# A change to a kernel

A Trainium2 kernel in raw Bass. Each change is traced through the code before it is run; then its result is given, and at the end why.

## The inputs

From the reference program:

~~~python
kernel_name = 'mk_macaron_d4_jaxref_r8_4f9ed2'
~~~

The reference program's inputs, by name, type and shape:

~~~text
L0_attn_x: float32 [4, 256, 256]
L0_attn_w_qkv: float32 [256, 768]
L0_attn_w_out: float32 [256, 256]
L0_attn_ln_scale: float32 [16]
L0_attn_ln_bias: float32 [16]
L0_ffn_lut: float32 [16]
L0_ffn_gate_idx: int32 [688, 256]
L0_ffn_up_idx: int32 [688, 256]
L0_ffn_down_idx: int32 [256, 688]
L1_attn_freqs: float32 [256, 32, 2]
L1_attn_wq_w: float32 [2048, 256]
L1_attn_wq_b: float32 [2048]
L1_attn_wkv_a_w: float32 [64, 256]
L1_attn_wkv_b_w: float32 [4096, 64]
L1_attn_norm_w: float32 [64]
L1_attn_out_w: float32 [256, 2048]
L1_attn_out_b: float32 [256]
L1_ffn_W_router: float32 [256, 8]
L1_ffn_We_gate: float32 [8, 256, 176]
L1_ffn_We_up: float32 [8, 256, 176]
L1_ffn_We_down: float32 [8, 176, 256]
L1_ffn_Ws_gate: float32 [256, 352]
L1_ffn_Ws_up: float32 [256, 352]
L1_ffn_Ws_down: float32 [352, 256]
L2_attn_Wq: float32 [256, 2048]
L2_attn_Wk: float32 [256, 2048]
L2_attn_Wv: float32 [256, 2048]
L2_attn_Wa: float32 [256, 16]
L2_attn_ba: float32 [16]
L2_attn_Wb: float32 [256, 16]
L2_attn_bb: float32 [16]
L2_attn_Wg: float32 [256, 2048]
L2_attn_Wo: float32 [2048, 256]
L2_attn_qcw: float32 [2048, 4]
L2_attn_qcb: float32 [2048]
L2_attn_kcw: float32 [2048, 4]
L2_attn_kcb: float32 [2048]
L2_attn_vcw: float32 [2048, 4]
L2_attn_vcb: float32 [2048]
L2_attn_ln_w: float32 [128]
L2_attn_ln_b: float32 [128]
L2_ffn_gate_w: float32 [64, 256]
L2_ffn_gate_up_proj: float32 [64, 256, 192]
L2_ffn_down_proj: float32 [64, 96, 256]
L2_ffn_shared_gate_w: float32 [192, 256]
L2_ffn_shared_up_w: float32 [192, 256]
L2_ffn_shared_down_w: float32 [256, 192]
L3_attn_wq: float32 [256, 256]
L3_attn_wk: float32 [256, 64]
L3_attn_wv: float32 [256, 64]
L3_attn_wo: float32 [256, 256]
L3_attn_wiq: float32 [256, 16]
L3_attn_wik: float32 [256, 16]
L3_attn_cwa: float32 [16]
L3_attn_cwb: float32 [16]
L3_ffn_w_up_q: int32 [1024, 256]
L3_ffn_w_up_scale: float32 [1024, 4]
L3_ffn_b_up: float32 [1024]
L3_ffn_w_up_lora_a: float32 [256, 16]
L3_ffn_w_up_lora_b: float32 [16, 1024]
L3_ffn_w_down_q: int32 [256, 1024]
L3_ffn_w_down_scale: float32 [256, 16]
L3_ffn_b_down: float32 [256]
L3_ffn_w_down_lora_a: float32 [1024, 16]
L3_ffn_w_down_lora_b: float32 [16, 256]
~~~

## The kernel

This version passes the check below. Parts that the changes do not touch are left out, as marked.

~~~python
import math
from contextlib import ExitStack
import concourse.bass as bass
from concourse import mybir
ALU = mybir.AluOpType
ACT = mybir.ActivationFunctionType
F32 = mybir.dt.float32
I32 = mybir.dt.int32
U16 = mybir.dt.uint16
BF16 = mybir.dt.bfloat16
AX_X = mybir.AxisListType.X
AX_XY = mybir.AxisListType.XY
P = 128
BATCH, SEQ, D = 4, 256, 256
TOKENS = BATCH * SEQ
TILES = TOKENS // P
KC = D // P
HALF = 512
# ... lines 19 to 29 left out
        self.nc, self.name, self.ctx, self.sems = nc, name, ExitStack(), []
# ... lines 31 to 33 left out
    def sb(self, name, shape, dt=F32):
        return self.ctx.enter_context(self.nc.sbuf_tensor(f"{self.name}_{name}_{self.seen}", shape, dt))
    def ps(self, name, shape, dt=F32):
        return self.ctx.enter_context(self.nc.psum_tensor(f"{self.name}_{name}_{self.seen}", shape, dt))
    def sem(self, name):
        if Stage.over and len(Stage.over) + len(self.sems) >= COUNTED:
            self.nc.clear_and_free_semaphores(Stage.over)
            self.nc.all_engine_barrier()
            Stage.over = []
        s = self.nc.alloc_semaphore(f"{self.name}_{name}_{self.seen}")
        self.sems.append(s)
        return s
    def block(self):
        self.blocks = ExitStack()
        return self.blocks.enter_context(self.nc.Block())
# ... lines 49 to 55 left out
        def sb(name, shape, dt=F32):
            return ctx.enter_context(nc.sbuf_tensor(name, shape, dt))
        self.x = sb("x", [P, TILES, D])
        self.xnT = sb("xnT", [P, KC, TOKENS])
        self.ident = sb("ident", [P, P])
        self.ident_bf16 = sb("ident_bf16", [P, P], BF16)
        self.ones = sb("ones", [P, P])
        self.before = sb("before", [P, P])
        self.upto = sb("upto", [P, P])
        self.after = sb("after", [P, P])
# ... lines 66 to 86 left out
def norm_stage(nc, core, kept=None, prefetch=None):
# ... lines 88 to 99 left out
        turned = st.sem("turned")
        per_half = TILES // HALVES
        over, Stage.over = Stage.over, []
        block = st.block()
        if over:
            @block.gpsimd
            def _(pool):
                nc.clear_and_free_semaphores(over)
        if prefetch is not None:
            @block.sync
            def _(sp):
                prefetch(sp)
# ... lines 112 to 128 left out
        def _(act):
            act.wait_ge(mean_var_done, TILES)
            act.activation(sd[:], mean_var[:, :, 1], ACT.Sqrt, bias=core.norm_eps[:]).then_inc(sd_done, 1)
            for h in range(HALVES):
                act.wait_ge(turned, KC * per_half * (h + 1))
                act.copy(core.xnT[:, 0, h * HALF:(h + 1) * HALF], turn[:, 0, h, :])
        @block.tensor
        def _(pe):
            for i in range(WARM):
                pe.matmul(turn[:, i % KC, (i // KC) % HALVES, :], core.ident[:], core.zeros[:, 0:HALF],
                          start=True, stop=True)
            for t in range(TILES):
                pe.wait_ge(xn_ready, t + 1)
                for c in range(KC):
                    pe.transpose(turn[:, c, t // per_half, (t % per_half) * P:(t % per_half + 1) * P],
                                 xn[:, t, c * P:(c + 1) * P], core.ident[:]).then_inc(turned, 1)
# ... lines 145 to 184 left out
        block = st.block()
# ... lines 186 to 213 left out
        def _(act):
            for u in range(UNITS0):
                for h in range(HALVES):
                    act.wait_ge(up_done, 2 * u + h + 1)
                    if u > 0:
                        act.wait_ge(hidden_ready, 2 * (u - 1) + h + 1)
                    act.activation(gate[h][0:units.rows(u), :], units.gate_rows(u, banks(h)), ACT.Silu)\
                        .then_inc(silu_done, 1)
# ... lines 222 to 273 left out
        table = st.sb("table", [P, LUT])
# ... lines 275 to 317 left out
        block = st.block()
# ... lines 319 to 332 left out
        def _(sp):
            sp.dma_start(idx[:, 0, :], idx_in[0]).then_inc(idx_loaded[0], 16)
            for q, x_loaded in enumerate(core.x_loaded):
                sp.dma_start(core.x[:, 2 * q:2 * q + 2, :], x_in[:, 2 * q:2 * q + 2, :]).then_inc(x_loaded, 16)
            sp.dma_start(table[:], lut.partition_broadcast(P)).then_inc(table_loaded, 16)
            for u in range(1, UNITS0):
                sp.dma_start(idx[:, u, 0:units.width(u)], idx_in[u, :, 0:units.width(u)]).then_inc(idx_loaded[u], 16)
            sp.wait_ge(filled, 5)
            idle(sp)
# ... lines 342 to 586 left out
        def sb(tensor, shape):
            return ctx.enter_context(nc.sbuf_tensor(f"{name}_{tensor}", shape, F32))
# ... lines 589 to 593 left out
    def load(self, sp, qkv, angles, out):
        sp.dma_start(self.w_qkv[:], qkv.rearrange("(c p) n -> p c n", p=P)).then_inc(self.qkv_loaded, 16)
        sp.dma_start(self.angle[:], angles).then_inc(self.qkv_loaded, 16)
        sp.dma_start(self.w_out[:], out.rearrange("(c p) n -> p c n", p=P)).then_inc(self.out_loaded, 16)
class Asked:
    def __init__(self, nc, ctx, name, shapes):
        self.at = [ctx.enter_context(nc.sbuf_tensor(f"{name}_{tensor}", shape, F32)) for tensor, shape in shapes]
        self.loaded = nc.alloc_semaphore(f"{name}_loaded")
        self.all = 16 * len(shapes)
    def load(self, sp, *sources):
        for at, source in zip(self.at, sources):
            sp.dma_start(at[:], source).then_inc(self.loaded, 16)
# ... lines 606 to 608 left out
        w, angle, loaded = held.w_qkv, held.angle, held.qkv_loaded
# ... lines 610 to 614 left out
        projected = st.sem("projected")
# ... lines 616 to 619 left out
        turned = st.sem("turned")
        block = st.block()
# ... lines 622 to 649 left out
        def _(pool):
            pool.wait_ge(loaded, 32)
            for t in range(TILES):
                pool.wait_ge(raw_ready, t + 1)
                if t >= 2:
                    pool.wait_ge(turned, 2 * (t - 1))
                pool.tensor_tensor(by_sin[t % 2][:].rearrange("p (n j) -> p n j", j=HALF_HEAD),
                                   raw[t % 2][:].rearrange("p (n j) -> p n j", j=HALF_HEAD),
                                   factor(t, 1), ALU.mult).then_inc(sin_ready, 1)
# ... lines 659 to 679 left out
def turn_stage(nc, core, name, src, chunks, dst, affine=None):
    with Stage(nc, name) as st:
        banks = [st.ps(f"bank{b}", [P, 4, P]) for b in range(4)]
        turned = st.sem("turned")
        copied = [st.sem(f"copied{e}") for e in range(2)]
        block = st.block()
# ... lines 686 to 688 left out
        def _(pe):
            for t in range(TILES):
                if t >= 4:
                    pe.wait_ge(copied[t % 2], (t - 4) // 2 + 1)
                for c in range(chunks):
                    tr = pe.transpose(banks[t % 4][:, c, :], src[:, t, c * P:(c + 1) * P], core.ident[:])
                tr.then_inc(turned, 1)
# ... lines 696 to 721 left out
        w, loaded = held.w_out, held.out_loaded
        banks = [st.ps(f"bank{q}", [P, 2, D]) for q in range(4)]
        projected = st.sem("projected")
        block = st.block()
        @block.tensor
        def _(pe):
            pe.wait_ge(loaded, 16)
            for t in range(TILES):
                for c in range(KC):
                    mm = pe.matmul(banks[t // 2][:, t % 2, :], oT[:, c, t * P:(t + 1) * P], w[:, c, :],
                                   start=(c == 0), stop=(c == KC - 1))
                mm.then_inc(projected, 1)
        @block.vector
        def _(dve):
            for q in range(4):
                dve.wait_ge(projected, 2 * q + 2)
                dve.tensor_tensor(core.x[:, 2 * q:2 * q + 2, :], core.x[:, 2 * q:2 * q + 2, :],
                                  banks[q][:], ALU.add)
# ... lines 740 to 768 left out
        block = st.block()
# ... lines 770 to 872 left out
        def sb(name, shape):
            return ctx.enter_context(nc.sbuf_tensor(f"l0a_{name}", shape, F32))
# ... lines 875 to 900 left out
            summed = st.sem("summed")
            raw_ready = st.sem("raw_ready")
            turned = st.sem("turned")
# ... lines 904 to 965 left out
                def take(m):
                    act.wait_ge(summed, m + 1)
                    if m >= 2:
                        act.wait_ge(turned, m - 1)
                    act.copy(raw[m % 2][:], ps_o[:, 0:SEQ]).then_inc(raw_ready, 1)
# ... lines 971 to 1018 left out
        oT = sb("oT", [P, KC, TOKENS])
        turn_stage(nc, core, "l0_turn_o", o, KC, oT)
        project_stage(nc, core, "l0_project", oT, held)
class Held:
    def __init__(self, nc, ctx, name, t, layer, experts, units, f):
        def sb(tensor, shape):
            return ctx.enter_context(nc.sbuf_tensor(f"{name}_{tensor}", shape, F32))
# ... lines 1026 to 1031 left out
    def load(self, sp):
        t, layer = self.t, self.layer
        sp.dma_start(self.router[:], t[f"{layer}_router"].rearrange("(c p) n -> p c n", p=P)).then_inc(self.router_loaded, 16)
        sp.dma_start(self.shared_in[:], t[f"{layer}_shared_in_w"]).then_inc(self.shared_loaded, 16)
        sp.dma_start(self.shared_out[:], t[f"{layer}_shared_out_w"]).then_inc(self.shared_loaded, 16)
# ... lines 1037 to 1043 left out
def l1_experts_stage(nc, core, name, t, xn, rows, results, held, idle):
    E = EXPERTS1
# ... lines 1046 to 1059 left out
        ones = st.sb("ones", [P, E])
        spare = st.sb("spare", [P, 1])
# ... lines 1062 to 1104 left out
        table_ready = st.sem("table_ready")
        copied = st.sem("copied")
        rows_ready = st.sem("rows_ready")
        logits_ready = st.sem("logits_ready")
        step_done = st.sem("step_done")
        shifted = st.sem("shifted")
        exp_ready = st.sem("exp_ready")
# ... lines 1112 to 1132 left out
        stored = st.sem("stored")
        back_loaded = [st.sem(f"back_loaded{i}") for i in range(TILES)]
        back_added = st.sem("back_added")
        block = st.block()
# ... lines 1137 to 1415 left out
LATENT = 64
# ... lines 1417 to 1420 left out
class L1Folded:
    def __init__(self, nc, ctx):
        def sb(name, shape):
            return ctx.enter_context(nc.sbuf_tensor(f"l1f_{name}", shape, F32))
# ... lines 1425 to 1430 left out
    def load(self, sp, t):
        sp.dma_start(self.wa[:], t["l1_wkv_a"].rearrange("(c p) n -> p c n", p=P)).then_inc(self.latent_loaded, 16)
        sp.dma_start(self.gain[:], t["l1_norm_w"].partition_broadcast(P)).then_inc(self.latent_loaded, 16)
class L1Weights:
    def __init__(self, nc, ctx):
        def sb(name, shape):
            return ctx.enter_context(nc.sbuf_tensor(f"l1w_{name}", shape, F32))
# ... lines 1438 to 1445 left out
    def load(self, sp, t):
        sp.dma_start(self.columns[:], t["l1_columns"]).then_inc(self.small_loaded, 16)
        sp.dma_start(self.wk[:], t["l1_wk"]).then_inc(self.small_loaded, 16)
        sp.dma_start(self.wq[:], t["l1_wq"]).then_inc(self.wq_loaded, 16)
        sp.dma_start(self.wv[:], t["l1_wv"]).then_inc(self.wo_loaded, 16)
        sp.dma_start(self.wo[:], t["l1_wo"]).then_inc(self.wo_loaded, 16)
# ... lines 1452 to 1459 left out
        ps = st.ps("ps", [P, TILES, LATENT])
        turn = st.ps("turn", [P, HALVES, HALF])
        eps_ready = st.sem("eps_ready")
        projected = st.sem("projected")
# ... lines 1464 to 1466 left out
        step_done = st.sem("step_done")
        lat_ready = st.sem("lat_ready")
        turned = st.sem("turned")
        cleared = st.sem("cleared")
        block = st.block()
        @block.gpsimd
        def _(pool):
            pool.memset(eps[:], RMS_EPS).then_inc(eps_ready, 1)
            pool.memset(latT[:, 0, :], 0.0).then_inc(cleared, 1)
            pool.memset(latT[:, 1, :], 0.0).then_inc(cleared, 1)
# ... lines 1477 to 1522 left out
class WideProject:
    PARTS = 4
# ... lines 1525 to 1527 left out
        self.loaded = [nc.alloc_semaphore(f"wide_loaded{i}") for i in range(self.PARTS)]
    def load(self, sp, i, at):
        sp.dma_start(at[:].rearrange("p a c n -> p (a c n)").rearrange("p (h d) -> p h d", d=D),
                     self.weights[i * self.per:(i + 1) * self.per].rearrange("h p d -> p h d")).then_inc(self.loaded[i], 16)
def wide_project_stage(nc, core, name, oT, project, early, heads, l3):
    w_up, w_down, up_q, up_scale, up_a, up_b, down_q, down_scale, down_a, down_b = l3
    with Stage(nc, name) as st:
# ... lines 1535 to 1544 left out
        banks = [st.ps(f"bank{q}", [P, 2, D]) for q in range(4)]
        ranks = [st.ps(f"rank{i}", [P, HALF]) for i in range(4)]
        projected = st.sem("projected")
        taken = st.sem("taken")
# ... lines 1549 to 1555 left out
        block = st.block()
        per = project.per
        G = P // BLOCK3
# ... lines 1559 to 1630 left out
def l1_attention(nc, core, wt, b_out, idle):
# ... lines 1632 to 1634 left out
    with ExitStack() as ctx:
        def sb(name, shape):
            return ctx.enter_context(nc.sbuf_tensor(f"l1a_{name}", shape, F32))
# ... lines 1638 to 1640 left out
        oT = sb("oT", [P, PAIRS1, TOKENS])
        l1_latent_stage(nc, core, wt, lat, latT)
        with Stage(nc, "l1_heads") as st:
# ... lines 1644 to 1655 left out
            row = st.sb("row", [P, D])
# ... lines 1657 to 1664 left out
            turned = st.sem("turned")
            eT_ready = st.sem("eT_ready")
            summed = st.sem("summed")
# ... lines 1668 to 1674 left out
            PARTS = ((0, P), (P, 3 * P))
# ... lines 1676 to 1681 left out
            def _(sp):
                sp.dma_start(row[:], b_out.partition_broadcast(P)).then_inc(bias_loaded, 16)
                idle(sp)
# ... lines 1685 to 1700 left out
            def _(pe):
                def project(j):
                    if j > 0:
                        pe.wait_ge(q_ready, j)
                    for c in range(KC):
                        mm = pe.matmul(ps_q[:], q_fold[:, j // 2, c, :],
                                       core.xnT[:, c, (j % 2) * HALF:(j % 2 + 1) * HALF],
                                       start=(c == 0), stop=(c == KC - 1))
                    mm.then_inc(q_done, 1)
                def scores(n):
# ... lines 1711 to 1714 left out
                    for j, (lo, hi) in enumerate(PARTS):
                        for i in range(2):
                            rows = slice(i * LATENT, (i + 1) * LATENT)
# ... lines 1718 to 1730 left out
                def values(n):
# ... lines 1732 to 1735 left out
                    for k in range(2):
                        for i in range(2):
# ... lines 1738 to 1741 left out
                            if k == 1:
                                mm.then_inc(summed, 1)
# ... lines 1744 to 1782 left out
            def _(act):
                def take_q(j):
# ... lines 1785 to 1788 left out
                    act.activation(qT[p % 2][:, (j % 2) * HALF:(j % 2 + 1) * HALF], ps_q[:], ACT.Identity,
                                   bias=q_bias[:, p:p + 1]).then_inc(q_ready, 1)
                def exps(m):
                    n = m // 2
                    act.wait_ge(shift_ready, 2 * m + 2)
                    if m >= NE:
                        act.wait_ge(turned, m - NE + 1)
                    if n >= 4:
                        act.wait_ge(inverse_ready, n - 3)
                    for j, (lo, hi) in enumerate(PARTS):
                        at = 2 * j + m % 2
                        act.activation(e[m % NE][:, lo:hi], logit[m % 4][:, lo:hi], ACT.Exp,
                                       bias=shift[:, m % 4, j:j + 1], scale=-1.0,
                                       accum_out=total[:, n % 4, at:at + 1]).then_inc(exp_done, 1)
                def take_o(n):
                    p, b = n // BATCH, n % BATCH
                    act.wait_ge(summed, 2 * (n + 1))
                    act.copy(oT[:, p, b * SEQ:(b + 1) * SEQ], ps_o[:]).then_inc(o_copied, 1)
# ... lines 1807 to 1817 left out
            def _(dve):
# ... lines 1819 to 1828 left out
                def copy_eT(m):
                    dve.wait_ge(turned, m + 1)
                    if m >= 4:
                        dve.wait_ge(summed, 2 * (m // 2 - 1))
# ... lines 1833 to 1856 left out
HEADS2 = 16
DH2 = 128
TAPS = 4
# ... lines 1860 to 1958 stand in the diff
    order.update({f"b{c}{i}": [] for c in range(2) for i in range(3)})
# ... lines 1960 to 1984 left out
            order["b12"] += [("o", h)]
# ... lines 1986 to 1992 stand in the diff
    TOP, LOW = slice(0, WIDE), slice(WIDE, P)
# ... lines 1994 to 1998 left out
    S = range(SY)
    PAD = TAPS - 1
    Q, K, V, G = range(4)
# ... lines 2002 to 2004 left out
    with Stage(nc, "l2_heads") as st:
        row = st.sb("row", [P, BATCH, CHUNKS2, P])
# ... lines 2007 to 2030 left out
        o = st.sb("o", [P, TILES, DH2])
        on = st.sb("on", [P, TILES, DH2])
# ... lines 2033 to 2035 left out
        rstd = st.sb("rstd", [P, TILES])
# ... lines 2037 to 2042 stand in the diff
            if name[0] == "p":
                return name, ps_p[half if what == "k" else 0][:]
# ... lines 2045 to 2047 left out
        w_loaded = first_w.loaded
# ... lines 2049 to 2059 left out
        z_ready = [st.sem(f"z_ready{c}") for c in range(2)]
# ... lines 2061 to 2063 left out
        rstd_ready = st.sem("rstd_ready")
        eps_added = st.sem("eps_added")
# ... lines 2066 to 2072 stand in the diff
            return ap.rearrange("p (s c) d -> p c s d", c=CHUNKS2)[:, c]
        def m_first(c, s):
# ... lines 2075 to 2080 left out
        def first_and_eye(c, s, q):
            at, eye_at = s // 2 * PAIR + s % 2 * P + q.start, s // 2 * PAIR + 2 * P
            both = first_of[c][q, at:2 * eye_at - at].rearrange("p (a n) -> p a n", a=2)
# ... lines 2084 to 2099 left out
        def _(sp):
            def load_weights(p):
# ... lines 2102 to 2104 left out
                sp.dma_start(conv[b][:], conv_heads[p]).then_inc(w_loaded[b], 16)
                sp.dma_start(w[b][:], w_heads[p]).then_inc(w_loaded[b], 16)
            def load_row(p):
                if p >= 1:
                    sp.wait_ge(gap_ready, 4 * p)
# ... lines 2110 to 2115 stand in the diff
                    load_row(h + 1)
                if h + 2 < HEADS2:
                    load_weights(h + 2)
            for b in range(2):
                sp.wait_ge(filled["p0"], nth["p0", "g", HEADS2 - 2 + b])
                project_out.load(sp, b, w[b])
        @block.tensor
        def _(pe):
# ... lines 2124 to 2138 left out
            def project(p, which, what, half):
                for c in range(KC):
                    project_from(p, which, what, half, c)
            def level(n, c, h):
# ... lines 2143 to 2181 left out
            def corner(c, h):
                pe.wait_ge(read[f"b{c}0"], nth[f"b{c}0", "w64", h])
                pe.wait_ge(z_ready[c], h + 1)
# ... lines 2185 to 2189 left out
            def query_key(c, h):
                if c == 0:
                    pe.wait_ge(feat_ready[Q], h + 1)
# ... lines 2193 to 2202 left out
            def turn_values(c, h):
                if c == 1:
                    pe.wait_ge(feat_ready[V], h + 1)
# ... lines 2206 to 2208 left out
            def key_key(c, p):
                if c == 0:
                    pe.wait_ge(feat_ready[K], p + 1)
# ... lines 2212 to 2216 left out
            def turn_o(h, half):
                pe.wait_ge(on_ready, 2 * h + half + 1)
                begin(f"p{half}", "o", h)
                for j in range(4):
                    tr = pe.transpose(ps_p[half][:, j * P:(j + 1) * P], on[:, 4 * half + j, :], core.ident[:])
                tr.then_inc(filled[f"p{half}"], 1)
            def multiply(name, what, h, lhsT, rhs):
                begin(name, what, h)
# ... lines 2225 to 2234 stand in the diff
            level(1, 1, 0)
            for h in range(HEADS2):
# ... lines 2237 to 2239 left out
                level(2, 0, h)
# ... lines 2241 to 2289 left out
                multiply("b12", "qs", h, lambda s: cols(feat[Q][h % 2], 1, s), lambda s: state[:, s, :])
                if more:
                    project_from(p, G, "g", 1, 0)
                pe.wait_ge(read["b10"], nth["b10", "ks", h])
                pe.wait_ge(diagonal_ready[1], 2 * h + 2)
                pe.wait_ge(read["b11"], nth["b11", "corner", h])
# ... lines 2296 to 2305 stand in the diff
                if t % 2 == 0:
                    pe.wait_ge(read[EARLY_BANK[t // 2]], EARLY_READS[t // 2])
                for a in range(4):
                    if a == 0 and t == 0:
                        pe.wait_ge(gated, 4)
                    mm = pe.matmul(early_sum(t), oT[:, a, t * P:(t + 1) * P], first_part[:, a, :],
# ... lines 2312 to 2317 left out
        def _(act):
            def take(p, which, what, half):
# ... lines 2320 to 2323 left out
                act.wait_ge(filled[name], nth[name, what, p])
                src = bank_of.rearrange("p (s n) -> p s n", n=SEQ)
                act.copy(padded[which][:, 2 * half:2 * half + 2, PAD:], src)
                act.activation(taps[which][:, 2 * half:2 * half + 2, :], src, ACT.Identity,
                               bias=conv[b][:, which, TAPS:TAPS + 1],
                               scale=conv[b][:, which, TAPS - 1:TAPS]).then_inc(read[name], 1)
# ... lines 2330 to 2345 left out
            def exps(p, which):
                for c in range(2):
                    act.wait_ge(cut_ready[which], 2 * p + c + 1)
                    m = (e1, e2)[which][c]
                    if which == 0:
                        act.activation(flat(m[:]), flat(m[:]), ACT.Exp).then_inc(e_ready[0], 1)
                    else:
                        act.activation(flat(m[:]), flat(m[:]), ACT.Exp, bias=log_scale[:]).then_inc(e_ready[1], 1)
            def keep_z(c, h):
# ... lines 2355 to 2357 left out
                last.then_inc(z_ready[c], 1)
# ... lines 2359 to 2364 left out
            def take_corner(c, h):
                name = f"b{c}1"
                act.wait_ge(filled[name], nth[name, "corner", h])
                for side, half in enumerate(SIDES):
                    last = act.copy(Y[c][TOP, side::2, LOW], bank[c][1][half, side::2, 0:WIDE])
                last.then_inc(read[name], 1)
            def scaled(name, what, h, dst, c, column):
                act.wait_ge(filled[name], nth[name, what, h])
                for s in S:
                    last = act.activation(dst[:, s, :], tile_of_bank[name][:, s, :], ACT.Copy,
                                          scale=columns(h, column, c)[:, s:s + 1])
                last.then_inc(read[name], 1)
            def whole(name, what, h, dst):
                act.wait_ge(filled[name], nth[name, what, h])
                act.copy(flat(dst[:]), flat(tile_of_bank[name][:])).then_inc(read[name], 1)
            def shape_o(h, half):
                act.wait_ge(filled[f"p{half}"], nth[f"p{half}", "o", h])
                if h >= 1 and half == (1 if h < HEADS2 - 1 else 0):
# ... lines 2383 to 2401 stand in the diff
                    exps(p, 0)
                    act.wait_ge(w_loaded[p % 2], 32 * (p // 2 + 1))
                    take(p, K, "k", 0)
                if h >= 1:
                    silu(h, V)
# ... lines 2407 to 2422 left out
                if more:
                    take(p, V, "v", 0)
                if h >= 1:
                    shape_o(h - 1, 1)
# ... lines 2427 to 2434 stand in the diff
                whole("b01", "u", h, u[0])
                whole("b02", "state", h, state)
                if more:
                    silu(p, Q)
                scaled("b12", "qs", h, o_state, 1, FROM_START)
# ... lines 2440 to 2446 left out
        def _(dve):
# ... lines 2448 to 2473 left out
            def level(n, c, h):
# ... lines 2475 to 2479 left out
                before = eyes
                if n > 1:
                    dve.wait_ge(read[name], nth[name, f"m{n - 1}", h])
                    before = mz[c][:, :, 1, :]
# ... lines 2484 to 2497 left out
            def take_w(what, c, h):
                name = f"b{c}0"
                dve.wait_ge(filled[name], nth[name, what, h])
                if what == "w32":
                    dve.tensor_copy(w32[c][:], bank[c][0][:, :, 0:BK]).then_inc(read[name], 1)
                else:
                    dve.wait_ge(z_ready[c], h + 1)
# ... lines 2505 to 2522 left out
            def normalise(h, some):
# ... lines 2524 to 2527 left out
                for t in some:
                    last = dve.tensor_scalar(on[:, t, :], o[:, t, :], mean_var[:, t, 0:1], rstd[:, t:t + 1],
                                             ALU.subtract, ALU.mult)
                last.then_inc(on_ready, 1)
            def gate_o(h):
                for half in range(2):
                    dve.wait_ge(read[f"p{half}"], nth[f"p{half}", "o", h])
                    name = BANK_OF["g"][half]
# ... lines 2536 to 2541 stand in the diff
            for q in BLOCKS:
                for c in range(2):
                    for pair in range(2):
                        at = pair * PAIR + 2 * P
                        last = dve.tensor_copy(first_of[c][q, at:at + BK], core.ident[q, q])
                last.then_inc(constants_ready, 1)
            dve.wait_ge(constants_ready, 13)
# ... lines 2549 to 2554 stand in the diff
            for h in range(HEADS2):
                p, more, late = h + 1, h + 1 < HEADS2, h >= 1
                level(1, 0, h)
                level(1, 1, h)
                level(2, 0, h)
                level(2, 1, h)
# ... lines 2561 to 2621 left out
        def _(pool):
            def gaps(p, which):
                pool.wait_ge(row_loaded, 16 * (p + 1))
                for c in range(2):
# ... lines 2626 to 2633 left out
                    pool.tensor_tensor(m[:], a, b, ALU.subtract).then_inc(gap_ready, 1)
# ... lines 2635 to 2648 left out
            pool.memset(log_scale[:], float(-0.5 * math.log(DH2))).then_inc(constants_ready, 1)
            pool.memset(minus_half[:], -0.5).then_inc(constants_ready, 1)
# ... lines 2651 to 2656 stand in the diff
                if h + 1 < HEADS2:
                    gaps(h + 1, 0)
# ... lines 2659 to 2663 left out
class FirstHeads:
    def __init__(self, nc):
        self.loaded = [nc.alloc_semaphore(f"l2a_w_loaded{b}") for b in range(2)]
    def load(self, sp, conv, conv_heads, w, w_heads):
        for b in range(2):
            sp.dma_start(conv[b][:], conv_heads[b]).then_inc(self.loaded[b], 16)
            sp.dma_start(w[b][:], w_heads[b]).then_inc(self.loaded[b], 16)
def l2_attention(nc, core, rows, w_gates, b_gates, w_heads, conv_heads, ln_w, ln_b, w_out, l3):
    with ExitStack() as ctx:
        oT = ctx.enter_context(nc.sbuf_tensor("l2a_oT", [P, HEADS2, TOKENS], F32))
        w = [ctx.enter_context(nc.sbuf_tensor(f"l2a_w{b}", [P, 4, KC, DH2], F32)) for b in range(2)]
# ... lines 2675 to 2691 stand in the diff
    EG = HALF // S
    GROUPS = E // EG
    PAIRS = EG // 2
    SETS = 3
    PADS = 8 - TOP2
    UNKNOWN = float(4 * TOKENS)
    BOTH = (slice(0, S), slice(S, P))
    UNITS = HALVES * SHARED2
    with Stage(nc, name) as st:
# ... lines 2701 to 2722 left out
        row = st.sb("row", [P, GROUPS, PAIRS])
# ... lines 2724 to 2747 left out
        ROWS = P // PAIRS
# ... lines 2749 to 2754 left out
        table_ready = st.sem("table_ready")
# ... lines 2756 to 2759 left out
        step_done = st.sem("step_done")
# ... lines 2761 to 2786 left out
        stored = [st.sem(f"stored{b}") for b in range(2)]
# ... lines 2788 to 2792 left out
        block = st.block()
# ... lines 2794 to 2798 left out
        def _(sp):
# ... lines 2800 to 2812 left out
            for b in range(2):
                sp.wait_ge(stored[b], 16 * PAIRS * GROUPS // 2)
            rows = results.rearrange("(t p k) d -> t p k d", p=P, k=TOP2)
# ... lines 2816 to 2820 left out
        def _(pool):
# ... lines 2822 to 2831 left out
            def take(g, pairs=range(PAIRS)):
# ... lines 2833 to 3190 left out
def l1_ffn(nc, core, name, t, n, idle=None):
# ... lines 3192 to 3194 left out
        norm_stage(nc, core, xn, prefetch=held.load)
# ... lines 3196 to 3200 left out
        norm_stage(nc, core, xn, prefetch=held.load)
# ... lines 3202 to 3211 left out
def l3_ffn_stage(nc, core, name, w_up, w_down, b_up, b_down, idle=None, out=None):
    with Stage(nc, name) as st:
        bias = st.sb("bias", [P, CHUNKS3])
        row = st.sb("row", [P, D])
# ... lines 3216 to 3219 left out
        loaded = st.sem("loaded")
# ... lines 3221 to 3227 left out
        stored = st.sem("stored")
        block = st.block()
# ... lines 3230 to 3259 left out
        def _(act):
            act.wait_ge(loaded, 32)
            for f in range(CHUNKS3):
                act.wait_ge(up_done, HALVES * f + 1)
                act.activation(hidden[:, f, 0:HALF], ps_up[HALVES * f % NB][:], ACT.Relu,
                               bias=bias[:, f:f + 1]).then_inc(first_half, 1)
# ... lines 3266 to 3282 left out
def l3_attention(nc, core, held, asked):
    SCALE = 1.0 / float(HEAD) ** 0.5
    GROUP = P // HEAD
    with ExitStack() as ctx:
        def sb(name, shape):
            return ctx.enter_context(nc.sbuf_tensor(f"l3a_{name}", shape, F32))
# ... lines 3289 to 3291 left out
        oT = sb("oT", [P, KC, TOKENS])
        rope_qkv_stage(nc, core, "l3_qkv", held, HEADS + KV3, qk, KV3 * HEAD, lambda t: v[:, t, :, :])
        turn_stage(nc, core, "l3_turn", qk, KC, qT)
        with Stage(nc, "l3_heads") as st:
# ... lines 3296 to 3299 left out
            R = 2 * KV3
# ... lines 3301 to 3304 left out
            both = st.sb("both", [P, TILES, 2, KV3])
# ... lines 3306 to 3325 left out
            step_done = st.sem("step_done")
            shifted = st.sem("shifted")
            exp_ready = st.sem("exp_ready")
# ... lines 3329 to 3337 left out
            z_ready = st.sem("z_ready")
# ... lines 3339 to 3344 left out
            summed = st.sem("summed")
# ... lines 3346 to 3445 left out
            def _(pool):
                pool.wait_ge(asked.loaded, asked.all)
                pool.tensor_copy(diagonal[:].rearrange("p (h d) -> p h d", d=HEAD), across(rows[:], GROUP, HEAD))\
                    .then_inc(rows_turned, 1)
                for t in range(TILES):
                    pool.wait_ge(w_ready, 1)
                    pool.tensor_tensor(wide(vw[:, t, :]), repeated(v[:, t, :, :]), spread(t), ALU.mult)\
                        .then_inc(vw_ready, 1)
# ... lines 3454 to 3521 left out
def build(nc, t, out):
    with ExitStack() as ctx:
        core = Core(nc, ctx)
        folding = ctx.enter_context(ExitStack())
        folded = L1Folded(nc, folding)
        with nc.sbuf_tensor("l0_w", [P, UNITS0, IN0 + D], F32) as w:
# ... lines 3528 to 3556 left out
        asked = Asked(nc, ctx, "l3a_rows", (("taste", [P, 2, HEAD]), ("own", [P, P // HEAD]), ("inside", [P, 2, P])))
# ... lines 3558 to 3670 left out
    Stage.over = []
# ... lines 3672 to 3674 left out
~~~

## The check

Each version is built for the chip and then run in the instruction-level simulator with its race detector on. The run must end, and the outputs must be finite and agree with the reference within bounds. A version can fail by a data race, a semaphore race, a deadlock, NaN or inf, wrong values, a read of memory that it has not written, or a refusal by the build. The simulator fills memory that was never written with NaN and refuses most reads of bytes that still belong to an earlier tile.

## Change 1, to the kernel above

~~~diff
--- before.py
+++ after.py
@@ -1860,99 +1860,6 @@
 CHUNKS2 = SEQ // P
 LOG_BEFORE_B, LOG_UPTO, B, NEG_BG, TO_END, FROM_START = range(6)
 COLUMNS = 6
-def l2_decay_stage(nc, core, asked, table, rows_out):
-    with Stage(nc, "decay") as st:
-        w, row = asked.at
-        z = st.sb("z", [P, TILES, 2 * HEADS2])
-        size = st.sb("size", [P, TILES, 2 * HEADS2])
-        below = st.sb("below", [P, TILES, 2 * HEADS2])
-        log_a = st.sb("log_a", [P, TILES, HEADS2])
-        log_b = st.sb("log_b", [P, TILES, HEADS2])
-        b = st.sb("b", [P, TILES, HEADS2])
-        upto = st.sb("upto", [P, HEADS2, TILES])
-        sums = st.sb("sums", [P, 3, TILES, HEADS2])
-        rows = st.sb("rows", [P, P])
-        ps = st.ps("ps", [P, TILES, 2 * HEADS2])
-        banks = [st.ps(f"bank{i}", [P, HALF]) for i in range(4)]
-        ps_upto, ps_before, ps_after = (x[:, 0:P].rearrange("p (t h) -> p t h", t=TILES) for x in banks[0:3])
-        ps_rows = banks[3][:, 0:P]
-        stored = st.sem("stored")
-        projected = st.sem("projected")
-        z_ready = st.sem("z_ready")
-        b_ready = st.sem("b_ready")
-        act_step = st.sem("act_step")
-        log_ready = st.sem("log_ready")
-        log_b_ready = st.sem("log_b_ready")
-        summed = st.sem("summed")
-        upto_ready = st.sem("upto_ready")
-        turned = st.sem("turned")
-        rows_ready = st.sem("rows_ready")
-        taken = st.sem("taken")
-        exp_ready = st.sem("exp_ready")
-        step_done = st.sem("step_done")
-        block = st.block()
-        @block.sync
-        def _(sp):
-            sp.wait_ge(rows_ready, 1)
-            sp.dma_start(rows_out.rearrange("h t p -> (h t) p"), rows[:]).then_inc(stored, 16)
-            sp.wait_ge(stored, 16)
-        @block.tensor
-        def _(pe):
-            pe.wait_ge(asked.loaded, asked.all)
-            for t in range(TILES):
-                for c in range(KC):
-                    mm = pe.matmul(ps[:, t, :], core.xnT[:, c, t * P:(t + 1) * P], w[:, c, :],
-                                   start=(c == 0), stop=(c == KC - 1))
-            mm.then_inc(projected, 1)
-            pe.wait_ge(log_ready, 1)
-            for x, m in zip(banks, (core.upto, core.before, core.after)):
-                pe.matmul(x[:, 0:P], m[:], log_a[:].rearrange("p t h -> p (t h)"), start=True, stop=True)\
-                    .then_inc(summed, 1)
-            pe.wait_ge(upto_ready, 1)
-            pe.transpose(ps_rows, upto[:].rearrange("p h t -> p (h t)"), core.ident[:]).then_inc(turned, 1)
-        @block.scalar
-        def _(act):
-            act.wait_ge(z_ready, 1)
-            act.activation(b[:], z[:, :, HEADS2:], ACT.Sigmoid).then_inc(b_ready, 1)
-            act.activation(size[:], z[:], ACT.Abs).then_inc(act_step, 1)
-            act.wait_ge(act_step, 1)
-            act.activation(size[:], size[:], ACT.Exp, scale=-1.0).then_inc(act_step, 1)
-            act.wait_ge(act_step, 2)
-            act.activation(size[:], size[:], ACT.Ln, bias=core.ones[:, 0:1]).then_inc(act_step, 1)
-            act.wait_ge(summed, 3)
-            act.wait_ge(taken, 2)
-            for i, x in enumerate((ps_upto, ps_before, ps_after)):
-                act.activation(sums[:, i], x, ACT.Exp).then_inc(exp_ready, 1)
-        @block.vector
-        def _(dve):
-            def column(k):
-                return table[:, :, k, :].rearrange("p h t -> p t h")
-            dve.wait_ge(asked.loaded, asked.all)
-            dve.wait_ge(projected, 1)
-            dve.tensor_tensor(z[:], ps[:], row[:].unsqueeze(1).broadcast_to([P, TILES, 2 * HEADS2]), ALU.add)\
-                .then_inc(z_ready, 1)
-            dve.wait_ge(z_ready, 1)
-            dve.tensor_scalar(below[:], z[:], 0.0, None, ALU.min).then_inc(step_done, 1)
-            dve.wait_ge(step_done, 1)
-            dve.wait_ge(act_step, 3)
-            dve.tensor_tensor(log_a[:], below[:, :, 0:HEADS2], size[:, :, 0:HEADS2], ALU.subtract).then_inc(log_ready, 1)
-            dve.tensor_tensor(log_b[:], below[:, :, HEADS2:], size[:, :, HEADS2:], ALU.subtract).then_inc(log_b_ready, 1)
-            dve.wait_ge(summed, 1)
-            dve.tensor_copy(upto[:].rearrange("p h t -> p t h"), ps_upto).then_inc(upto_ready, 1)
-            dve.wait_ge(upto_ready, 1)
-            dve.tensor_copy(column(LOG_UPTO), upto[:].rearrange("p h t -> p t h")).then_inc(taken, 1)
-            dve.wait_ge(summed, 2)
-            dve.wait_ge(log_b_ready, 1)
-            dve.tensor_tensor(column(LOG_BEFORE_B), ps_before, log_b[:], ALU.add).then_inc(taken, 1)
-            dve.wait_ge(turned, 1)
-            dve.tensor_copy(rows[:], ps_rows).then_inc(rows_ready, 1)
-            dve.wait_ge(b_ready, 1)
-            dve.tensor_copy(column(B), b[:])
-            dve.wait_ge(exp_ready, 3)
-            dve.tensor_scalar(column(FROM_START), sums[:, 0], float(DH2) ** -0.5, None, ALU.mult)
-            dve.scalar_tensor_tensor(out=column(NEG_BG), in0=sums[:, 1], scalar=-1.0 / DH2, in1=b[:],
-                                     op0=ALU.mult, op1=ALU.mult)
-            dve.tensor_copy(column(TO_END), sums[:, 2])
 LEVELS2 = 4
 def l2_fill_counts():
     order = {f"p{half}": [] for half in range(2)}
@@ -1986,7 +1893,8 @@
     for half in range(2):
         order[f"p{half}"] += [("o", HEADS2 - 1)]
     return {(bank, what, h): n + 1 for bank, uses in order.items() for n, (what, h) in enumerate(uses)}
-def l2_heads_stage(nc, core, w_heads, conv_heads, table, rows, affine, first_w, conv, oT, w, spare, project_out):
+def l2_heads_stage(nc, core, asked, w_heads, conv_heads, table, rows, affine, first_w, conv, oT, w, spare,
+                   project_out):
     LEVELS = LEVELS2
     BK = P // 4
     WIDE = P // 2
@@ -2037,6 +1945,22 @@
         ps_p = [st.ps(f"ps_p{i}", [P, HALF]) for i in range(2)]
         bank = [[st.ps(f"bank{c}{i}", [P, SY, P]) for i in range(3)] for c in range(2)]
         tile_of_bank = {f"b{c}{i}": bank[c][i] for c in range(2) for i in range(3)}
+        w_gates, gates_row = asked.at
+        of_on = on[:].rearrange("p t d -> p (t d)")
+        of_o = o[:].rearrange("p t d -> p (t d)")
+        per_gate = TILES * HEADS2
+        def by_token(view, n):
+            return view[:, n * per_gate:(n + 1) * per_gate].rearrange("p (t h) -> p t h", t=TILES)
+        def both(view, n):
+            return view[:, 2 * n * per_gate:2 * (n + 1) * per_gate].rearrange("p (t h) -> p t h", t=TILES)
+        gate_z, gate_size, gate_below = (both(of_on, n) for n in range(3))
+        log_a, log_b = by_token(of_on, 6), by_token(of_on, 7)
+        beta, from_start, before_it, to_end = (by_token(of_o, n) for n in range(4))
+        upto = of_o[:, 4 * per_gate:5 * per_gate].rearrange("p (h t) -> p h t", t=TILES)
+        log_rows = of_o[:, 5 * per_gate:6 * per_gate]
+        ps_gates = both(bank[0][0][:].rearrange("p s n -> p (s n)"), 0)
+        ps_upto, ps_before, ps_after = (by_token(bank[1][0][:].rearrange("p s n -> p (s n)"), n) for n in range(3))
+        ps_rows = bank[1][0][:, 3, :]
         BANK_OF = {"k": ("p0", "p1"), "q": ("b01", "b11"), "v": ("p0", "b12"), "g": ("b02", "p0")}
         def projected(what, half):
             name = BANK_OF[what][half]
@@ -2066,7 +1990,23 @@
         on_ready = st.sem("on_ready")
         shaped_ready = st.sem("shaped_ready")
         gated = st.sem("gated")
+        gates_summed = st.sem("gates_summed")
+        gate_z_ready = st.sem("gate_z_ready")
+        below_ready = st.sem("below_ready")
+        size_step = st.sem("size_step")
+        log_a_ready = st.sem("log_a_ready")
+        log_b_ready = st.sem("log_b_ready")
+        log_summed = st.sem("log_summed")
+        upto_ready = st.sem("upto_ready")
+        upto_turned = st.sem("upto_turned")
+        log_rows_ready = st.sem("log_rows_ready")
+        log_rows_stored = st.sem("log_rows_stored")
+        decay_exp_ready = st.sem("decay_exp_ready")
+        logs_ready = st.sem("logs_ready")
+        table_ready = st.sem("table_ready")
         block = st.block()
+        def column(k):
+            return table[:, :, k, :].rearrange("p h t -> p t h")
         def columns(h, k, c):
             return table[:, h, k, :].rearrange("p (s c) -> p c s", c=CHUNKS2)[:, c, :]
         def tiles(ap, c):
@@ -2110,6 +2050,9 @@
                 sp.dma_start(row[:].rearrange("p s c n -> p (s c n)"),
                              rows[p].rearrange("t n -> (t n)").partition_broadcast(P))\
                     .then_inc(row_loaded, 16)
+            sp.wait_ge(log_rows_ready, 1)
+            sp.dma_start(rows.rearrange("h t p -> (h t) p"), log_rows).then_inc(log_rows_stored, 16)
+            sp.wait_ge(log_rows_stored, 16)
             load_row(0)
             for h in range(HEADS2):
                 if h + 1 < HEADS2:
@@ -2225,10 +2168,28 @@
                 for s in S:
                     mm = pe.matmul(tile_of_bank[name][:, s, :], lhsT(s), rhs(s), start=True, stop=True)
                 mm.then_inc(filled[name], 1)
-            for which, what in ((K, "k"), (Q, "q"), (V, "v"), (G, "g")):
+            pe.wait_ge(asked.loaded, asked.all)
+            for t in range(TILES):
+                for c in range(KC):
+                    mm = pe.matmul(ps_gates[:, t, :], core.xnT[:, c, t * P:(t + 1) * P], w_gates[:, c, :],
+                                   start=(c == 0), stop=(c == KC - 1))
+            mm.then_inc(gates_summed, 1)
+            for half in range(2):
+                project(0, K, "k", half)
+            pe.wait_ge(log_a_ready, 1)
+            for n, m in enumerate((core.upto, core.before, core.after)):
+                mm = pe.matmul(bank[1][0][:, n, :], m[:], log_a.rearrange("p t h -> p (t h)"), start=True, stop=True)
+            mm.then_inc(log_summed, 1)
+            for half in range(2):
+                project(0, Q, "q", half)
+            pe.wait_ge(upto_ready, 1)
+            pe.transpose(ps_rows, upto.rearrange("p h t -> p (h t)"), core.ident[:]).then_inc(upto_turned, 1)
+            for which, what in ((V, "v"), (G, "g")):
                 for half in range(2):
                     project(0, which, what, half)
             pe.wait_ge(constants_ready, 13)
+            pe.wait_ge(log_rows_ready, 1)
+            pe.wait_ge(decay_exp_ready, 4)
             for c in range(2):
                 key_key(c, 0)
             level(1, 0, 0)
@@ -2296,10 +2257,10 @@
                 multiply("b11", "u", h, lambda s: Y[1][:, s, :], lambda s: r[:, s, :])
                 if more:
                     project_from(p, G, "g", 1, 1)
-                    level(1, 0, p)
                 pe.wait_ge(read["b11"], nth["b11", "u", h])
                 multiply("b12", "o", h, lambda s: qk[1][:, s, :], lambda s: u[1][:, s, :])
                 if more:
+                    level(1, 0, p)
                     level(1, 1, p)
             pe.wait_ge(project_out.loaded[0], 16)
             for t in range(TILES // 2):
@@ -2383,19 +2344,34 @@
                     act.wait_ge(gated, h)
                 act.activation(shaped[:, half * HALF:(half + 1) * HALF], ps_p[half][:], ACT.Identity,
                                bias=offset[:], scale=gain[:]).then_inc(read[f"p{half}"], 1)
+            act.wait_ge(gate_z_ready, 1)
+            act.activation(gate_size, gate_z, ACT.Abs).then_inc(size_step, 1)
+            act.wait_ge(size_step, 1)
+            act.activation(gate_size, gate_size, ACT.Exp, scale=-1.0).then_inc(size_step, 1)
+            act.wait_ge(size_step, 2)
+            act.activation(gate_size, gate_size, ACT.Ln, bias=core.ones[:, 0:1]).then_inc(size_step, 1)
             act.wait_ge(constants_ready, 13)
             act.wait_ge(w_loaded[0], 32)
-            for which, what in ((K, "k"), (Q, "q"), (V, "v")):
+            for half in range(2):
+                take(0, K, "k", half)
+            act.wait_ge(log_b_ready, 1)
+            act.activation(beta, log_b, ACT.Exp).then_inc(decay_exp_ready, 1)
+            act.wait_ge(log_summed, 1)
+            act.wait_ge(log_rows_ready, 1)
+            for to, x in ((from_start, ps_upto), (before_it, ps_before), (to_end, ps_after)):
+                act.activation(to, x, ACT.Exp).then_inc(decay_exp_ready, 1)
+            for which, what in ((Q, "q"), (V, "v")):
                 for half in range(2):
                     take(0, which, what, half)
-            exps(0, 0)
-            exps(0, 1)
             silu(0, K)
             silu(0, Q)
             silu(0, V)
             for half in range(2):
                 take_gate(0, half)
+            exps(0, 0)
+            exps(0, 1)
             act.wait_ge(affine_ready, 2)
+            act.wait_ge(table_ready, 1)
             for h in range(HEADS2):
                 p, more = h + 1, h + 1 < HEADS2
                 if more:
@@ -2427,8 +2403,8 @@
                     shape_o(h - 1, 0)
                 if more:
                     silu(p, K)
+                take_corner(1, h)
                 take_corner(0, h)
-                take_corner(1, h)
                 if more:
                     take_gate(p, 0)
                     take(p, V, "v", 1)
@@ -2536,6 +2512,26 @@
                     dve.wait_ge(read[name], nth[name, "g", h])
                 dve.scalar_tensor_tensor(out=oT[:, h, :], in0=gate[h % 2][:], scalar=1.0, in1=shaped[:],
                                          op0=ALU.add, op1=ALU.mult).then_inc(gated, 1)
+            dve.wait_ge(asked.loaded, asked.all)
+            dve.wait_ge(gates_summed, 1)
+            dve.tensor_tensor(gate_z, ps_gates, gates_row[:].unsqueeze(1).broadcast_to([P, TILES, 2 * HEADS2]), ALU.add)\
+                .then_inc(gate_z_ready, 1)
+            dve.wait_ge(gate_z_ready, 1)
+            dve.tensor_scalar(gate_below, gate_z, 0.0, None, ALU.min).then_inc(below_ready, 1)
+            dve.wait_ge(below_ready, 1)
+            dve.wait_ge(size_step, 3)
+            dve.tensor_tensor(log_a, gate_below[:, :, 0:HEADS2], gate_size[:, :, 0:HEADS2], ALU.subtract)\
+                .then_inc(log_a_ready, 1)
+            dve.tensor_tensor(log_b, gate_below[:, :, HEADS2:], gate_size[:, :, HEADS2:], ALU.subtract)\
+                .then_inc(log_b_ready, 1)
+            dve.wait_ge(log_summed, 1)
+            dve.tensor_copy(upto.rearrange("p h t -> p t h"), ps_upto).then_inc(upto_ready, 1)
+            dve.wait_ge(log_b_ready, 1)
+            dve.tensor_tensor(column(LOG_BEFORE_B), ps_before, log_b, ALU.add).then_inc(logs_ready, 1)
+            dve.wait_ge(upto_ready, 1)
+            dve.tensor_copy(column(LOG_UPTO), upto.rearrange("p h t -> p t h")).then_inc(logs_ready, 1)
+            dve.wait_ge(upto_turned, 1)
+            dve.tensor_copy(log_rows, ps_rows).then_inc(log_rows_ready, 1)
             dve.wait_ge(affine.loaded, affine.all)
             dve.tensor_scalar(gain[:], gain[:], 0.5, None, ALU.mult).then_inc(affine_ready, 1)
             dve.tensor_scalar(offset[:], offset[:], 0.5, None, ALU.mult).then_inc(affine_ready, 1)
@@ -2549,6 +2545,14 @@
             for which in CONV_ORDER:
                 for j in range(TAPS - 1):
                     convolve(0, which, j)
+                if which == K:
+                    dve.wait_ge(decay_exp_ready, 4)
+                    dve.tensor_copy(column(B), beta)
+                    dve.tensor_scalar(column(FROM_START), from_start, float(DH2) ** -0.5, None, ALU.mult)
+                    dve.scalar_tensor_tensor(out=column(NEG_BG), in0=before_it, scalar=-1.0 / DH2, in1=beta,
+                                             op0=ALU.mult, op1=ALU.mult)
+                    dve.tensor_copy(column(TO_END), to_end).then_inc(table_ready, 1)
+            dve.wait_ge(table_ready, 1)
             for c in range(2):
                 first(c, 0)
                 turn_first(c, 0)
@@ -2651,6 +2655,7 @@
             for c in range(2):
                 pool.memset(Y[c][:], 0.0).then_inc(constants_ready, 1)
                 pool.memset(z[c][:], 0.0).then_inc(constants_ready, 1)
+            pool.wait_ge(logs_ready, 2)
             gaps(0, 0)
             gaps(0, 1)
             for h in range(HEADS2):
@@ -2675,17 +2680,15 @@
         conv = [ctx.enter_context(nc.sbuf_tensor(f"l2a_conv{b}", [P, 3, TAPS + 1], F32)) for b in range(2)]
         project = WideProject(nc, w_out)
         affine = Asked(nc, ctx, "l2_affine", (("gain", [P, 1]), ("offset", [P, 1])))
+        gates = Asked(nc, ctx, "l2_gates", (("w", [P, KC, 2 * HEADS2]), ("row", [P, 2 * HEADS2])))
         first_w = FirstHeads(nc)
         with nc.sbuf_tensor("l2a_table", [P, HEADS2, COLUMNS, TILES], F32) as table:
-            with ExitStack() as early:
-                gates = Asked(nc, early, "l2_gates", (("w", [P, KC, 2 * HEADS2]), ("row", [P, 2 * HEADS2])))
-                def load_first(sp):
-                    gates.load(sp, w_gates.rearrange("(c p) n -> p c n", p=P), b_gates.partition_broadcast(P))
-                    first_w.load(sp, conv, conv_heads, w, w_heads)
-                    affine.load(sp, ln_w.rearrange("(d a) -> d a", a=1), ln_b.rearrange("(d a) -> d a", a=1))
-                norm_stage(nc, core, prefetch=load_first)
-                l2_decay_stage(nc, core, gates, table, rows)
-            l2_heads_stage(nc, core, w_heads, conv_heads, table, rows, affine, first_w, conv, oT, w, l3[:2], project)
+            def load_first(sp):
+                gates.load(sp, w_gates.rearrange("(c p) n -> p c n", p=P), b_gates.partition_broadcast(P))
+                first_w.load(sp, conv, conv_heads, w, w_heads)
+                affine.load(sp, ln_w.rearrange("(d a) -> d a", a=1), ln_b.rearrange("(d a) -> d a", a=1))
+            norm_stage(nc, core, prefetch=load_first)
+            l2_heads_stage(nc, core, gates, w_heads, conv_heads, table, rows, affine, first_w, conv, oT, w, l3[:2], project)
         wide_project_stage(nc, core, "l2_project", oT, project, w, HEADS2, l3)
 def l2_experts_stage(nc, core, name, t, xn, results, cleared, held):
     E, S = EXPERTS2, CAPACITY2
~~~

### Trace

1. The hunks in order.
- Removes `l2_decay_stage` with its buffers, PSUM tiles and semaphores.
- `l2_heads_stage` gains `asked`.
- New views: `gate_z`, `gate_size`, `gate_below`, `log_a`, `log_b` in `on`; `beta`, `from_start`, `before_it`, `to_end`, `upto`, `log_rows` in `o`; `ps_gates` in `bank[0][0]`; `ps_upto`, `ps_before`, `ps_after`, `ps_rows` in `bank[1][0]`.
- Fourteen semaphores and `column(k)`.
- SP stores `log_rows` into `rows` before `load_row(0)`.
- PE: gate matmuls, prefix sums and a transpose among the head-0 projections; waits on `log_rows_ready`, `decay_exp_ready`.
- PE: `level(1, 0, p)` moves behind the "b12" "o" multiply.
- ACT: Abs, Exp, Ln, four Exps; `exps(0, *)` moved later; wait on `table_ready`.
- ACT: `take_corner` order swapped.
- DVE: gate chain, two table columns, `log_rows`.
- DVE: four more columns after the K convolution.
- POOL waits `logs_ready` 2.
- `gates` allocated in `ctx`.

2. Do the views fit? `per_gate` = 8·16 = 128. `on` and `o` hold 8·128 = 1024 elements per partition. `both` covers 0–255, 256–511, 512–767; `log_a` 768–895, `log_b` 896–1023. In `o`: four views over 0–511, `upto` 512–639, `log_rows` 640–767. All disjoint. `ps_rows` = `bank[1][0][:, 3, :]` needs SY = 4, which `early` use of BATCH = 4 sequences suggests; 4·128 fp32 fill one bank. SBUF growth is 384 bytes for `gates`. `both` is a new local; `first_and_eye` assigns its own local `both`, so no clash.

3. Gate matmuls: for t = 0, 3, 7 the output is columns 0–31, 96–127, 224–255 of one bank, `start` at c = 0. Each group closes before the next starts, as the Trainium skill, "PSUM — Partial Sum Buffer", requires; clearing the bits leaves data intact. DVE reads `ps_gates` after `gates_summed` 1. PE writes b00 again only after `log_rows_ready`, which follows that read through `gate_z_ready` waits on DVE. Closed.

4. The gate chain. `gate_z` → `gate_z_ready` (waited by ACT and DVE) → `below_ready` 1 and `size_step` 3 → `log_a`, `log_b`, each with a semaphore. Each `size_step` increment is waited before the next is issued. Values: `beta` = exp(min(z,0) − ln(1+e^−|z|)) = sigmoid(z), the quantity the old Sigmoid gave, differing only by table error. Ln with `bias=core.ones[:, 0:1]` is carried over.

5. Bank b10, four users. PE writes slots 0–2, incrementing `log_summed` on the last matmul; matmuls complete in program order. DVE then reads `ps_upto` (inc `upto_ready`) and next `ps_before` (inc `logs_ready`). PE runs `pe.wait_ge(upto_ready, 1)` and transposes into slot 3 of the same bank. Is the DVE read of `ps_before` ordered with that transpose? `upto_ready` belongs to the earlier instruction. The `tensor_tensor(column(LOG_BEFORE_B), ps_before, ...)` is issued after it, and its only waits are `log_summed` and `log_b_ready`. PE does not wait on `logs_ready` before the transpose. In the old stage `ps_rows` lay in `banks[3]`, apart from `ps_before` in `banks[1]`.

6. Could the Q projections between close it? `project(0, Q, "q", half)` uses b01 and b11, first uses of those banks in all likelihood; the body of `project_from` is left out. Its possible waits are `w_loaded` and `read[...]` of b01 or b11, none tied to this DVE read. So PE can stand at `upto_ready` with the Q projections done or running, and the transpose writes columns 384–511 while DVE reads columns 128–255, all 128 partitions. The same page states that two engines on one bank × quadrant collide even at disjoint columns. The pair is unordered on every schedule; whether it overlaps in time depends on the Q projections (four 512-column fp32 matmuls), which may delay the transpose past the read, but no semaphore ensures it.

7. ACT on b10: its three Exps come after `log_rows_ready` 1, incremented by the last DVE read of the bank (`ps_rows`). The `ps_before` read precedes it in DVE's FIFO. `key_key` and `level` wait `decay_exp_ready` 4, so later PE writes follow ACT. The four increments come from ACT alone, and only the total 4 is waited. This part of the bank's use is guarded, which makes the gap in step 5 stand out as the one unguarded pair.

8. Deadlock in the prologue? PE: gates, K projections (p0, p1), `log_a_ready` needs ACT's Ln, ACT's first work. ACT's `take(0, K)` needs `constants_ready` 13, part of which DVE gives after `log_rows`. DVE reaches `log_rows` through `log_summed` and `upto_turned`, both from PE before the V projection; neither needs ACT's take. V half 0 needs the p0 read by `take(0, K)`, which comes once constants are ready. G half 0 in b02, half 1 in p0 needs `take(0, V)`. ACT reaches it after `log_rows_ready`, already given. DVE's `decay_exp_ready` 4 comes before `take(0, Q)` on ACT, after the K takes. If `CONV_ORDER` put Q or V before K, those takes still need only PE and ACT. No cycle. POOL's constants precede its `logs_ready` wait; `row_loaded` follows the store chain, complete.

9. `table_ready` is raised by the last of four DVE writes; ACT and DVE wait for it. POOL waits `logs_ready` 2 for both log columns; both increments are DVE's and the total is waited. The writes of B, FROM_START, NEG_BG carry no increment of their own and rest on DVE's in-order queue. `rows` in DRAM: store waited at 16 before `load_row(0)`, formerly the same pattern.

10. Reuse of `on` and `o` by head 0: `normalise` writes `on` long after; ACT's read of `log_b` is covered by `decay_exp_ready`, PE's read of `log_a` by `log_summed`, PE's read of `upto` by `upto_turned`. The DMA read of `log_rows` finishes before `load_row(0)`, hence before `gaps`, on which head 0 depends. Covered by chains.

11. Reorders in the loop. `level(1, 0, p)` after "b12" "o": different banks, per-bank counts unchanged unless `level` uses b12 for c = 0; its lines are left out. `take_corner(1)` before `take_corner(0)`: separate banks b11, b01; ACT now waits for the c = 1 corner first, and PE's order of corners is left out. `exps(0, *)` later only delays `e_ready`; `cut_ready` producers are not printed.

12. Weighing. The build should accept the operands: one PSUM input per DVE instruction, fp32 throughout. No count mismatch or cycle was found in the printed lines. The one finding is the PE transpose into `bank[1][0][:, 3, :]` against the DVE read of `ps_before` in the same bank, with only `upto_ready`, an earlier instruction's signal, between them. It arises in the prologue of this stage, before the reordered loop. A pass would need a detector that judges only by bytes or by actual overlap in time. The forecast is a PSUM bank conflict reported as a data race.

Verdict before the run: it fails with a data race (chance of passing: 30 in 100).

### Result

The version failed with a data race.

~~~text
PsumBankConflict: PSUM bank conflict (core 0): PE WRITE(l2_heads_bank10_11113) and the earlier DVE READ(l2_heads_bank10_11113) both use PSUM bank 5, partitions 0-31, and nothing orders them: the earlier instruction is DVE instruction #1431 and engine PE is only synchronized with DVE instructions through #1430.
Prior Instruction I-18803 : DVE TensorTensor wait:S[l2_heads_log_b_ready_11113]>=1 out=[dt.float32@l2a_table_set:[[768, 128], [1, 8], [48, 16]]] in=[dt.float32@l2_heads_bank10_11113_set+128:[[512, 128], [1, 128]], dt.float32@l2_heads_on_11113_set+896:[[1024, 128], [1, 128]]] op=AluOpType.add  update:S[l2_heads_logs_ready_11113]++1
Current Instruction I-11244 :  PE Matmult wait:S[l2_heads_upto_ready_11113]>=1 out=[dt.float32@l2_heads_bank10_11113_set+384:[[512, 128], [1, 128]]] in=[dt.float32@ident_set:[[128, 128], [1, 128]], dt.float32@l2_heads_o_11113_set+512:[[1024, 128], [1, 128]]] start_tensor_calc=True stop_tensor_calc=True is_transpose=True tile_size=(128, 128) tile_position=(0, 0)  update:S[l2_heads_upto_turned_11113]++1
~~~

## Trying a fix

Steps 5 and 6 found this fault: DVE #1431 reads `ps_before` in bank 5, and PE's transpose knows DVE only through #1430, by `upto_ready`. PE has to wait for `logs_ready`; the total, 2, includes that read. Other printed uses of the bank are guarded.

~~~diff
--- before.py
+++ after.py
@@ -2184,4 +2184,5 @@
                 project(0, Q, "q", half)
             pe.wait_ge(upto_ready, 1)
+            pe.wait_ge(logs_ready, 2)
             pe.transpose(ps_rows, upto.rearrange("p h t -> p (h t)"), core.ident[:]).then_inc(upto_turned, 1)
             for which, what in ((V, "v"), (G, "g")):
~~~

The wait puts the transpose after DVE's read of `ps_before`. Both `logs_ready` increments come before DVE waits for `upto_turned`, and need only `log_summed`, `log_b_ready` and `upto_ready`, so no cycle arises. No increment is added, and POOL's wait for 2 still holds. The remaining risk is a second fault in the loop reorders, whose `level` and corner lines are partly left out; a pass is likely. Chance of passing: 83 in 100.

The patched version passed the check.

The run confirms that the wait closes the bank fault and hides no second one in the simulator; the patched version was not run on a chip. It cures the fault but gives up the overlap of the transpose with DVE's two table writes. A count of 1 would cover the `ps_before` read; the 2 also takes in the `LOG_UPTO` copy, which reads no PSUM. Issuing the `ps_before` read before the `upto` copy should also do, since `upto_ready` would then come from a later instruction of DVE's in-order queue; neither alternative was run.

## Why change 1 failed

The Trainium skill, "PSUM — Partial Sum Buffer", asks for PSUM to be guarded by bank and quadrant, not by address. The removed stage met this without a wait: `ps_before` lay in `banks[1]`, `ps_rows` in `banks[3]`.

On a chip an overlap raises `PSUM_COLLISION` and can give the reader wrong data; whether the timing overlaps is not run.

The trace in hindsight. Steps 5 and 6 decided it. Step 2's 384 bytes holds as a count per partition: the 256 + 128 bytes of `gates` now stay allocated through the heads stage, and the new views take no further space. Step 2 guessed SY = 4; the row of 512 in the message confirms it. Step 6 rested on the left-out `project_from`; the message shows that no wait there covers the read. Steps 8 and 11 rested on left-out lines; the patched version keeps those reorders and waits and passed, which settles them in the simulator only.

To carry over. When separate PSUM tiles are packed into slices of one bank, list every access to that bank by engine and quadrant. Check that any two accesses by different engines to one quadrant, reads as well as writes, are ordered by a wait or a chain of waits that takes in the completion of the earlier one. A signal from the producer of an instruction's own input covers only that producer and what is ordered before it.
